# A change to a kernel

A Trainium2 kernel in raw Bass. Each change is traced through the code before it is run; then its result is given, and at the end why.

## The inputs

From the reference program:

~~~python
kernel_name = 'mk_gnn_ffn_d2_gnn_r8_2bf898'
~~~

The reference program's inputs, by name, type and shape:

~~~text
x: float32 [6250, 256]
src: int32 [106250]
dst: int32 [106250]
edge_attr_3: float32 [106250, 3]
L0_gnn_W: float32 [256, 256]
L0_gnn_a_src: float32 [8, 32]
L0_gnn_a_dst: float32 [8, 32]
L0_gnn_edge_W: float32 [256, 3]
L0_gnn_edge_b: float32 [256]
L0_gnn_bias: float32 [256]
L0_ffn_W_fx: float32 [256, 512]
L0_ffn_b_fx: float32 [512]
L0_ffn_W_x: float32 [256, 512]
L0_ffn_b_x: float32 [512]
L0_ffn_W_slice: float32 [64, 64]
L0_ffn_b_slice: float32 [64]
L0_ffn_W_q: float32 [64, 64]
L0_ffn_W_k: float32 [64, 64]
L0_ffn_W_v: float32 [64, 64]
L0_ffn_W_out: float32 [512, 256]
L0_ffn_b_out: float32 [256]
L0_ffn_temperature: float32 [1, 8, 1, 1]
L1_gnn_W_u: float32 [8, 256]
L1_gnn_b_u: float32 [8]
L1_gnn_W_v: float32 [8, 256]
L1_ffn_Wr: float32 [256, 8]
L1_ffn_br: float32 [8]
L1_ffn_ln_g: float32 [8, 256]
L1_ffn_ln_b: float32 [8, 256]
L1_ffn_W1: float32 [8, 256, 1024]
L1_ffn_b1: float32 [8, 1024]
L1_ffn_W2: float32 [8, 1024, 256]
L1_ffn_b2: float32 [8, 256]
~~~

## The kernel

This version passes the check below. Parts that the changes do not touch are left out, as marked.

~~~python
import numpy as np
import concourse.bass as bass
from concourse import mybir
from contextlib import ExitStack
F32 = mybir.dt.float32
BF16 = mybir.dt.bfloat16
I32 = mybir.dt.int32
ALU = mybir.AluOpType
ACT = mybir.ActivationFunctionType
AX = mybir.AxisListType.X
N = 6250
E = 106250
D = 256
H = 8
HD = D // H
P = 125
NT = N // P
EP = E // P
Q = 128
QT = -(-N // Q)
NPAD = QT * Q
QL = N - (QT - 1) * Q
C = 4
WIN = 8
CLOG, WLOG = 2, 3
# ... lines 26 to 32 stand in the diff
LN_EPS = 1e-5
G = 64
FH = 8
X = 8
HID = 1024
MT = 106
# ... lines 39 to 41 left out
class Chain:
    def __init__(self, eng, sem, base=0):
        self.eng, self.sem, self.base, self.n = eng, sem, base, 0
    def link(self, ins, wait=True):
        ins.then_inc(self.sem, 1)
        self.n += 1
        if wait:
            self.wait()
    def wait(self, n=None):
        self.eng.wait_ge(self.sem, self.base + (self.n if n is None else n))
    def enter(self, i, k):
        self.outer, self.k, self.n0 = self.base, k, self.n
        self.base, self.n = self.base + self.n + i * k, 0
# ... lines 55 to 60 stand in the diff
    shape[axis] = n
    return a.broadcast_to(shape)
def peeled(eng, n, body):
    body(0, True)
    with eng.Fori(1, n) as u:
        body(u, False)
class Mem:
# ... lines 68 to 70 left out
    def clear(self):
        if self.sems:
            self.nc.clear_and_free_semaphores(self.sems)
            self.nc.all_engine_barrier()
    def sb(self, name, shape, dt=F32):
        return self.stack.enter_context(self.nc.sbuf_tensor(name, shape, dt))
    def ps(self, name, shape, dt=F32):
        return self.stack.enter_context(self.nc.psum_tensor(name, shape, dt))
    def sem(self, name):
# ... lines 80 to 93 left out
    def variance(self, v, ch, done, ts=slice(None)):
# ... lines 95 to 103 left out
    def scales(self, v, ch, done, ts=slice(None)):
# ... lines 105 to 107 left out
def sort_nodes(nc, K, ins, dr):
    with ExitStack() as stack:
        m = Mem(nc, stack)
        J, R, RB, W, GT, PG, B = 2, 10, 5, 10, 10, 5, 2
        EJ = EP // J
# ... lines 113 to 119 stand in the diff
        attrw = m.sb("p_attrw", [P, EP, 3])
        rec = m.sb("p_rec", [P, EP, 4])
# ... lines 122 to 136 left out
        zrow = m.sb("p_zrow", [NPAD - N, RX])
# ... lines 138 to 173 left out
        pH = [m.ps(f"o_pH{r}", [P, 512]) for r in range(2)]
# ... lines 175 to 192 left out
        xn_ok = m.sem("o_xn_ok"); t_ok = m.sem("o_t_ok"); xnT_ok = m.sem("o_xnT_ok"); h_ok = m.sem("o_h_ok")
        row_ok = m.sem("o_row_ok"); row_out = [m.sem(f"o_row_out{j}") for j in range(RB)]
        rows0 = dr["rows0"][0:N, :].rearrange("(p t) c -> p t c", t=NT)
        own0 = dr["own0"][0:N, :].rearrange("(p t) c -> p t c", t=NT)
        UR = 3
        cols = [(a, min(a + 8, NT)) for a in range(0, NT, 8)]
        lanes = (slice(0, PF), slice(PF, P))
        with nc.Block() as block:
            @block.sync
            def _(sp):
# ... lines 203 to 211 left out
                sp.wait_ge(consts, 2)
                sp.dma_start(dr["rec"][E:E + WIN * C, :].rearrange("(o e) c -> o (e c)", o=1).bitcast(F32), zrow[0:1, 0:4 * WIN * C]).then_inc(rec_out, 16)
                sp.dma_start(dr["rows0"][N:NPAD, :], zrow[:, 0:RW]).then_inc(misc_out, 16)
                sp.dma_start(dr["own0"][N:NPAD, :], zrow[:]).then_inc(misc_out, 16)
                sp.dma_start(dr["rows1"][N:NPAD, :], zrow[:, 0:RW]).then_inc(misc_out, 16)
                def kept(u):
# ... lines 218 to 230 stand in the diff
                    sp.wait_ge(row_out[j], 64 * (NT // RB))
                sp.wait_ge(rec_out, 48)
                sp.wait_ge(misc_out, 48)
                sp.wait_ge(x_out, 32)
            @block.gpsimd
            def _(pool):
# ... lines 237 to 242 left out
                pool.iota(spare[:], pattern=[[3, QT]], base=CMAX, channel_multiplier=0, allow_small_or_imprecise_dtypes=True)
                pool.iota(padc[:], pattern=[[0, 1]], base=N - QL, channel_multiplier=1, allow_small_or_imprecise_dtypes=True)
                pool.memset(following[:], float(E))
                pool.memset(lastp[:], 1.0)
                pool.memset(K["ident"][:], 0.0)
# ... lines 248 to 253 stand in the diff
                                   pattern=[[-1, 128]], channel_multiplier=1)
                pool.affine_select(out=K["tri"][:], in_=K["tri"][:], compare_op=ALU.is_gt, fill=0.0, base=0,
                                   pattern=[[1, 128]], channel_multiplier=-1)
                pool.affine_select(out=padc[:], in_=padc[:], compare_op=ALU.is_ge, fill=0.0, base=-QL, pattern=[[0, 1]],
# ... lines 258 to 264 stand in the diff
                pool.affine_select(out=amask[:], in_=amask[:], compare_op=ALU.is_ge, fill=0.0, base=HD - 1,
                                   pattern=[[HD, 4]], channel_multiplier=-1).then_inc(consts, 1)
                dview = ins["dst"].rearrange("(b e) -> b e", e=EJ)
                for t in range(NT):
                    if t % GT == 0:
                        pool.wait_ge(idx_ok, t // GT + 1)
                    if t >= R:
                        pool.wait_ge(used, t - R + 1)
                    pool.indirect_dma_start(out=drow[:, t % R, :], out_offset=None, in_=dview,
                                            in_offset=bass.IndirectOffsetOnAxis(ap=blk_i[:, t:t + 1], axis=0)
                                            ).then_inc(landed[t % R], 16)
# ... lines 276 to 278 left out
            def _(dve):
# ... lines 280 to 286 left out
                def count(t):
                    dve.wait_ge(landed[t % R], 16 * (t // R) + 16)
                    return v.tensor_scalar(drow[:, t % R, :], drow[:, t % R, :], node[:, t:t + 1], 0.0, ALU.is_lt, ALU.add, accum_out=cnt[:, t:t + 1]).then_inc(used, 1)
# ... lines 290 to 376 left out
                ch.link(v.tensor_scalar(diag[:], K["ident"][0:QT, 0:QT], dmax[:], float(C), ALU.mult, ALU.mult))
# ... lines 378 to 382 left out
                v.tensor_copy(K["end"][:], pC[:, 0, QT:QT + 1])
# ... lines 384 to 395 left out
            def _(act):
                s = nc.scalar
                act.dma_start(wn[:], ins["L0_gnn_W"].rearrange("(k p) i -> p k i", p=128)).then_inc(w_in, 16)
                for q, nm in enumerate(("L0_gnn_a_src", "L0_gnn_a_dst")):
# ... lines 400 to 405 stand in the diff
                s.activation(rstd[:], rstd[:], ACT.Sqrt).then_inc(sq, 1)
                act.wait_ge(rst, 1)
                def normed(u, r):
                    tc = bass.ds(W * u + r, 1)
                    s.activation(xn[:, r % 2, :], x[:, tc, :].rearrange("p a c -> p (a c)"), ACT.Identity,
                                 bias=nbias[:, tc], scale=rstd[:, tc]).then_inc(xn_ok, 1)
                def turned(u, r):
                    act.wait_ge(t_ok, W * u + (r + 1))
                    s.activation(xnT[:, r % 2, :, :], pT[r % 2][:, :, 0:P], ACT.Copy).then_inc(xnT_ok, 1)
                def rows(u, r, early):
                    act.wait_ge(h_ok, W * u + (r + 1))
# ... lines 417 to 423 stand in the diff
                            normed(u, r + 1)
                        turned(u, r)
                        if r > 0:
                            rows(u, r - 1, first and r - 1 < RB)
                    rows(u, W - 1, False)
# ... lines 429 to 431 left out
            def _(pe):
                t_ = nc.tensor
                bl = below[:].rearrange("p j (n t) -> p j t n", t=NT)
                pe.wait_ge(consts, 1)
# ... lines 436 to 499 left out
def windows(nc, K, ins, dr, m, dall, ew, recT, ew_in):
    T = lambda n: m.sem("x_" + n)
    GT = 7
# ... lines 503 to 507 left out
    more = m.sb("x_more", [Q, WIN * C, 4], I32)
# ... lines 509 to 542 left out
        def heads(g):
            eng.wait_ge(masked, g + 1)
            at = [place(GT * g + r) for r in mine]
            for r, (to, by) in zip(mine, at):
                piece(to, WIN * (GT * g + r), first3[who][g % 2])
            return at
# ... lines 549 to 552 left out
        before = heads(0)
# ... lines 554 to 559 left out
    with nc.Block() as block:
# ... lines 561 to 652 left out
        def _(sp):
            at = lambda ap: sp.value_load(ap, min_val=0, max_val=CMAX - WIN)
            to = at(K["end"][:])
            sp.wait_ge(tail_ok, 1)
            sp.dma_start(to_slots(to), flat(tailw[:])).then_inc(tail_out, 16)
# ... lines 658 to 661 left out
            with sp.Fori(0, QT - t0) as f:
                t = nc.s_assert_within(f + t0, 0, QT - 1)
                to = sp.value_load(K["dc"][0:1, bass.ds(t, 1)], min_val=0, max_val=CMAX + S3 * (QT - 1))
                sp.dma_start(dr["slots"][:, bass.ds(to, S3), :], chunks[:, bass.ds(WIN * t + S3, S3), :]).then_inc(mid_out, 16)
                sp.wait_ge(mid_out, 16 * f + 16)
                sp.sem_inc(pace, 1)
            with sp.Fori(0, count(sp)) as f:
                sp.wait_ge(more_ok, f + 1)
                sp.sem_inc(pace, 1)
                to = at(mdest[:])
                sp.dma_start(to_slots(to), flat(more[:])).then_inc(more_out, 16)
                sp.wait_ge(more_out, 16 * f + 16)
                sp.sem_inc(stored, 1)
def graph(nc, K, ins, dr, layer):
    first_layer = layer == 0
# ... lines 677 to 709 stand in the diff
            sdst, norm, wr, raw = K["sdst"], K["norm1"], K["wr"], K["raw"]
            fin = m.sb(L + "fin", [Q, D])
            turned = m.sb(L + "turned", [128, 2, Q])
            pT = m.ps(L + "pT", [128, 2, 256])
            pG = m.ps(L + "pG", [Q, 512])
        S = lambda n: m.sem(L + n)
# ... lines 716 to 726 stand in the diff
        def by_tile(eng, body, end):
            def tile(t, lo, last):
                body(t, lo, True, False, False)
                with eng.Fori(lo + 1, last) as i:
                    body(t, i, False, False, False)
                body(t, last, False, True, isinstance(t, int) and t == QT - 1)
# ... lines 733 to 737 left out
        with nc.Block() as block:
            @block.sync
            def _(sp):
                n2 = groups(sp, K)
                def load(u, r):
                    sp.dma_start(recs[:, r, :], dr["slots"][:, bass.ds(4 * u + r, 1), :].rearrange("q a c -> q (a c)").bitcast(F32)).then_inc(rec_in[r], 16)
                def relay(u, r):
                    sp.wait_ge(rows_in[r], 16 * C * (u + 1))
                    sp.sem_inc(rows_ok, 1)
                for r in range(R):
                    load(0, r)
                if not first_layer:
                    sp.dma_start(wr[:], ins["L1_ffn_Wr"].rearrange("(k p) e -> p k e", p=128)).then_inc(wr_in, 16)
                with sp.Fori(0, n2 + (2 if first_layer else 1)) as u:
# ... lines 752 to 758 stand in the diff
                    for r in range(R):
                        sp.wait_ge(rec_in[r], 16 * (n2 + 3))
                        sp.sem_inc(pace, 1)
                else:
                    for r in range(R):
                        relay(n2 + 1, r)
            @block.gpsimd
            def _(pool):
                n2 = groups(pool, K)
                def gather(u, first):
                    for r in range(R):
                        pool.wait_ge(rec_in[r], 16 * u + 16)
                        pool.sem_inc(pace, 1)
                        if not first:
                            pool.wait_ge(msg_ok, 4 * (u - 1) + (r + 1))
# ... lines 774 to 782 left out
            def _(pe):
                t_ = nc.tensor
                n2 = groups(pe, K)
                def transpose(u, r):
                    first = isinstance(u, int) and u == 0 and r == 0
                    u, r = u + r // R, r % R
                    pe.wait_ge(rec_in[r], 16 * u + 16)
                    if not first:
# ... lines 791 to 828 stand in the diff
                    for k in range(2):
                        last = t_.transpose(pT[:, k, 0:Q], fin[:, k * 128:(k + 1) * 128], K["ident"][:])
# ... lines 831 to 839 left out
                def body(t, i, opens, closes, ends):
# ... lines 841 to 862 stand in the diff
                    pe.sem_inc(turn_ok, 1)
                    pe.wait_ge(wr_in, 16)
                    by_tile(pe, body, end)
# ... lines 866 to 881 stand in the diff
                    s.activation(row_of(xk[:, bass.ds(t, 1), :]), fin[:], ACT.Copy).then_inc(moved, 1)
                def flip(t):
                    act.wait_ge(turn_ok, t + 2)
                    act.sem_inc(pace, 1)
                    s.activation(turned[:], pT[:, :, 0:Q], ACT.Copy).then_inc(turned_ok, 1)
                def keep(t):
                    act.wait_ge(routed, t + 2)
# ... lines 889 to 941 stand in the diff
                        flip(QT - 1)
                        keep(QT - 1)
                by_tile(act, body, end)
# ... lines 945 to 985 stand in the diff
                        dve.wait_ge(moved, t + 1)
# ... lines 987 to 1040 stand in the diff
    with eng.Fori(1, n - 1) as u:
        body(u, False, False)
    body(n - 1, False, True)
def slice_ffn(nc, K, ins, dr):
    with ExitStack() as stack:
# ... lines 1046 to 1054 left out
        w_in = m.sem("f_w_in")
# ... lines 1056 to 1060 left out
        with ExitStack() as s2:
            m2 = Mem(nc, s2)
            T = lambda n: m2.sem("f0_" + n)
# ... lines 1064 to 1086 left out
        with ExitStack() as s2:
            m2 = Mem(nc, s2)
            T = lambda n: m2.sem("f1_" + n)
            XB, W = 6, 6
# ... lines 1091 to 1095 left out
            den = m2.sb("f1_den", [Q, 2, FH])
# ... lines 1097 to 1103 left out
            with nc.Block() as block:
                @block.tensor
                def _(pe):
# ... lines 1107 to 1123 left out
                    def group(u, first, last_group):
                        for r in range(W + 1 if last_group else W):
# ... lines 1126 to 1130 left out
                            ends = last_group and r == W
# ... lines 1132 to 1159 left out
                    def keep(u, r):
                        t = W * u + r
                        act.wait_ge(s_ok, t + 1)
                        act.sem_inc(pace, 1)
                        s.activation(swT[:, :, bass.ds(t, 1), :].rearrange("p k a c -> p (k a) c"), pS[:, :, 0:Q], ACT.Copy).then_inc(swT_ok, 1)
# ... lines 1165 to 1329 left out
        with ExitStack() as s2:
            m2 = Mem(nc, s2)
            T = lambda n: m2.sem("f3_" + n)
            wuv = m2.sb("f3_wuv", [128, 2, 2 * H])
            bu = m2.sb("f3_bu", [Q, 2 * H])
            xnT = m2.sb("f3_xnT", [128, 2, 2, Q])
            RB, PB, GT, LAG = 8, 4, 7, 10
            row = m2.sb("f3_row", [Q, RB, RW])
            pY = [m2.ps(f"f3_pY{b}", [Q, 512]) for b in range(PB)]
            pT = [m2.ps(f"f3_pT{b}", [128, 2, 256]) for b in range(2)]
            pU = [m2.ps(f"f3_pU{b}", [Q, 512]) for b in range(2)]
            w_in = T("w_in"); init = T("init"); y_ok = T("y_ok"); y_used = T("y_used"); vch = T("vch")
            tile_ok = T("tile_ok"); stats = T("stats"); sq = T("sq"); rst = T("rst"); xn_ok = T("xn_ok"); t_ok = T("t_ok"); xnT_ok = T("xnT_ok"); u_ok = T("u_ok")
            row_ok = T("row_ok"); row_out = [T(f"row_out{j}") for j in range(RB)]
            ng, last_slot = QT // GT, QT + LAG + 2
            with nc.Block() as block:
# ... lines 1346 to 1394 left out
                def _(act):
# ... lines 1396 to 1400 left out
                    def normed(t):
                        act.wait_ge(rst, t // GT + 1)
                        if t >= RB:
                            act.wait_ge(row_out[t % RB], 16 * (t // RB))
                        s.activation(row[:, t % RB, 0:D], x1[:, t, :], ACT.Identity, bias=norm.nbias[:, t:t + 1],
                                     scale=norm.rstd[:, t:t + 1]).then_inc(xn_ok, 1)
                    def turned(t):
# ... lines 1408 to 1410 left out
                        s.activation(xnT[:, t % 2, :, :], pT[t % 2][:, :, 0:Q], ACT.Copy).then_inc(xnT_ok, 1)
# ... lines 1412 to 1418 left out
                            turned(t - 1)
                @block.vector
# ... lines 1421 to 1426 stand in the diff
                        dve.wait_ge(y_used, t + 1)
                        norm.tile(v, t, x1[:, t:t + 1, :]).then_inc(tile_ok, 1)
# ... lines 1429 to 1435 stand in the diff
                            dve.wait_ge(sq, g + 1)
                            norm.scales(v, ch, rst, slice(g * GT, (g + 1) * GT))
# ... lines 1438 to 1446 left out
def experts(nc, K, ins, dr, out):
    with ExitStack() as stack:
# ... lines 1449 to 1460 left out
        with ExitStack() as s2:
            m2 = Mem(nc, s2)
            T = lambda n: m2.sem("e0_" + n)
            x3 = K["x"]
            xall = m2.sb("e0_xall", [Q, QT, XW])
            GT = 7
            norm1, wr, raw = K["norm1"], K["wr"], K["raw"][:, 1:1 + QT, :]
            scale = m2.sb("e0_scale", [Q, QT])
# ... lines 1469 to 1484 left out
            ends = m2.sb("e0_ends", [Q, X])
# ... lines 1486 to 1490 left out
            own = m2.sb("e0_own", [1, MT, X])
# ... lines 1492 to 1495 left out
            B = 4
# ... lines 1497 to 1663 left out
        with ExitStack() as s2:
# ... lines 1665 to 1678 left out
            HK = KC // 2
# ... lines 1680 to 1693 left out
            with nc.Block() as block:
# ... lines 1695 to 1746 left out
                def _(pe):
# ... lines 1748 to 1757 left out
                    def hidden(u, b):
                        t = 2 * u + b
                        early = isinstance(t, int) and t < 2
# ... lines 1761 to 1830 left out
                def _(dve):
                    v = nc.vector
                    dve.wait_ge(b_in, 16)
                    def keep(u, b):
                        t = 2 * u + b
                        dve.wait_ge(x_in[b], 16 * u + 16)
                        if not (isinstance(u, int) and u == 0):
                            dve.sem_inc(pace, 1)
                        tc = bass.ds(t, 1)
                        v.tensor_copy(goal[:, b:b + 1], xs[:, b, D:D + 1])
                        v.tensor_tensor(wsec[:, b:b + 1], xs[:, b, D + 2:D + 3], second[:, tc], ALU.mult).then_inc(wch, 1)
                        dve.wait_ge(wch, t + 1)
                        if not (isinstance(t, int) and t == 0):
                            dve.sem_inc(pace, 1)
                        v.scalar_tensor_tensor(wgt[:, b:b + 1], xs[:, b, D + 1:D + 2], first_of[:, tc], wsec[:, b:b + 1], ALU.mult, ALU.add).then_inc(kept, 1)
                        v.tensor_copy(at[b][:], lst[:, bass.ds(t + 2, 1)]).then_inc(at_ok, 1)
                    def group(u, first, last_group):
                        for b in range(2):
# ... lines 1849 to 1854 left out
                            v.tensor_tensor(ys[:, b, :], pY[b][:], flat(b2[:, bass.ds(e, 1), :]), ALU.add).then_inc(sch, 1)
# ... lines 1856 to 1859 left out
                            if not last_group:
                                dve.wait_ge(ys_ok, t + 1)
                                dve.sem_inc(pace, 1)
                                keep(u + 1, b)
                    for b in range(2):
                        v.tensor_copy(at[b][:], lst[:, b:b + 1]).then_inc(at_ok, 1)
                    keep(0, 0)
                    keep(0, 1)
                    pairs_of_tiles(dve, last_pair(dve), group)
def layouts(inputs):
    T = np.ascontiguousarray
    return {
        "L0_gnn_WT": T(np.asarray(inputs["L0_gnn_W"]).T),
        "L0_gnn_edge_WT": T(np.asarray(inputs["L0_gnn_edge_W"]).T),
        "L1_gnn_WuT": T(np.asarray(inputs["L1_gnn_W_u"]).T),
        "L1_gnn_WvT": T(np.asarray(inputs["L1_gnn_W_v"]).T),
        "L0_ffn_WxT": T(np.asarray(inputs["L0_ffn_W_x"]).T),
    }
def program(nc, ins, out):
    with ExitStack() as stack:
        m = Mem(nc, stack)
        K = {"ident": m.sb("k_ident", [128, 128]), "tri": m.sb("k_tri", [128, 128]), "ones": m.sb("k_ones", [128, 128]),
# ... lines 1882 to 1884 left out
        def scratch(name, shape, dt=F32):
# ... lines 1886 to 1892 left out
        K["sdst"] = m.sb("k_sdst", [Q, QT, H])
# ... lines 1894 to 1924 left out
~~~

## The check

Each version is built for the chip and then run in the instruction-level simulator with its race detector on. The run must end, and the outputs must be finite and agree with the reference within bounds. A version can fail by a data race, a semaphore race, a deadlock, NaN or inf, wrong values, a read of memory that it has not written, or a refusal by the build. The simulator fills memory that was never written with NaN and refuses most reads of bytes that still belong to an earlier tile.

## Change 1, to the kernel above

~~~diff
--- before.py
+++ after.py
@@ -26,7 +26,9 @@
 REC = 4 * C
 NB = 64
 RW = D + 2 * H
-RX = RW + D
+MW = D + H
+OW = RW + H
+RX = OW + D
 CMAX = (E // C + 3 * QT + 6 * WIN) // 4 * 4
 WMAX = (E // (WIN * C) + 2 * QT + 8) // 4 * 4
 BIG = 1e30
@@ -55,6 +57,9 @@
     def leave(self, times):
         assert self.n == self.k, (self.n, self.k)
         self.base, self.n = self.outer, self.n0 + times * self.k
+def take(eng, sem):
+    eng.wait_ge(sem, 1)
+    eng.sem_inc(sem, -1)
 def over(ap, axis, n):
     a = ap.unsqueeze(axis)
     shape = list(a.shape)
@@ -113,7 +118,7 @@
         OHW = NT * NB
         PF = P // 16 * 16
         x = m.sb("p_x", [P, NT, D])
-        row = m.sb("p_row", [P, RB, RW])
+        row = m.sb("p_row", [P, RB, OW])
         norm = Norm(m, "p")
         wx = m.sb("p_wx", [128, 2, D + 2 * H])
         srcw = m.sb("p_srcw", [P, EP], I32)
@@ -218,13 +223,13 @@
                     for r in range(W):
                         sp.wait_ge(row_ok, W * u + (r + 1))
                         for l in lanes:
-                            sp.dma_start(rows0[l, bass.ds(W * u + r, 1), :].rearrange("p a c -> p (a c)"), row[l, r % RB, :]).then_inc(row_out[r % RB], 16)
-                            sp.dma_start(own0[l, bass.ds(W * u + r, 1), 0:RW].rearrange("p a c -> p (a c)"), row[l, r % RB, :]).then_inc(row_out[r % RB], 16)
+                            sp.dma_start(rows0[l, bass.ds(W * u + r, 1), :].rearrange("p a c -> p (a c)"), row[l, r % RB, 0:RW]).then_inc(row_out[r % RB], 16)
+                            sp.dma_start(own0[l, bass.ds(W * u + r, 1), 0:OW].rearrange("p a c -> p (a c)"), row[l, r % RB, :]).then_inc(row_out[r % RB], 16)
                 with sp.Fori(0, UR) as u:
                     kept(u)
                 sp.wait_ge(x_in, 32)
                 for l in lanes:
-                    sp.dma_start(own0[l, :, RW:RX], x[l, :, :]).then_inc(x_out, 16)
+                    sp.dma_start(own0[l, :, OW:RX], x[l, :, :]).then_inc(x_out, 16)
                 with sp.Fori(UR, NT // W) as u:
                     kept(u)
                 for j in range(RB):
@@ -248,6 +253,7 @@
                 pool.memset(K["tri"][:], 1.0)
                 pool.memset(K["ones"][:], 1.0)
                 pool.memset(amask[:], 1.0)
+                pool.memset(row[:], 1.0)
                 pool.memset(zrow[:], 0.0).then_inc(consts, 1)
                 pool.wait_ge(consts, 1)
                 pool.affine_select(out=K["ident"][:], in_=K["ident"][:], compare_op=ALU.not_equal, fill=1.0, base=0,
@@ -258,7 +264,7 @@
                                    channel_multiplier=1)
                 pool.affine_select(out=lastp[:], in_=lastp[:], compare_op=ALU.is_ge, fill=0.0, base=1 - QT, pattern=[[0, 1]],
                                    channel_multiplier=1)
-                pool.memset(zrow[:, D:D + H], -BIG)
+                pool.memset(zrow[:, MW:RW], -BIG)
                 pool.affine_select(out=amask[:], in_=amask[:], compare_op=ALU.is_ge, fill=0.0, base=0,
                                    pattern=[[-HD, 4]], channel_multiplier=1).then_inc(consts, 1)
                 pool.wait_ge(consts, 2)
@@ -400,6 +406,7 @@
                     act.dma_start(aa[:, :, q:q + 1], ins[nm].rearrange("h (d o) -> (h d) o", o=1).rearrange("(k p) o -> p k o", p=128), allow_slow_non_contiguous=True).then_inc(w_in, 16)
                 act.dma_start(wx[:, :, 0:D], ins["L0_gnn_WT"].rearrange("(k p) o -> p k o", p=128), allow_slow_non_contiguous=True).then_inc(w_in, 16)
                 act.wait_ge(w_in, 64)
+                act.wait_ge(consts, 1)
                 act.wait_ge(wa_ok, 1)
                 s.activation(wx[:, :, D:D + 2 * H], pW[:, :, 0:2 * H], ACT.Copy).then_inc(wx_ok, 1)
                 act.wait_ge(stats, 1)
@@ -417,7 +424,8 @@
                     if not early:
                         act.sem_inc(pace, 1)
                         act.wait_ge(row_out[r % RB], 64 * (W // RB) * u + 64 * (r // RB))
-                    s.activation(row[:, r % RB, :], pH[r % 2][:, 0:RW], ACT.Copy).then_inc(row_ok, 1)
+                    s.activation(row[:, r % RB, 0:MW].rearrange("p (h w) -> p h w", h=H)[:, :, 0:HD], pH[r % 2][:, 0:D].rearrange("p (h w) -> p h w", h=H), ACT.Copy)
+                    s.activation(row[:, r % RB, MW:OW], pH[r % 2][:, D:RW], ACT.Copy).then_inc(row_ok, 1)
                 def group(u, first, last_group):
                     for r in range(W):
                         if r < W - 1 or not last_group:
@@ -677,33 +685,31 @@
     vscale = layer == 1
     rows_d, xk = dr[f"rows{layer}"], K["x"]
     L = f"g{layer}_"
-    MW = D + H
     with ExitStack() as stack:
         m = Mem(nc, stack)
         if first_layer:
             dall = m.sb(L + "dall", [Q, QT, RX])
             ew = m.sb(L + "ew", [128, C, D])
-            recT = m.sb(L + "recT", [128, 2, Q])
+            recT = m.sb(L + "recT", [128, Q])
             ew_in = m.sem(L + "ew_in")
             with ExitStack() as s2:
                 windows(nc, K, ins, dr, Mem(nc, s2), dall, ew, recT, ew_in)
         R = 4
         recs = m.sb(L + "recs", [Q, R, REC])
         rows = m.sb(L + "rows", [Q, R, C, RW])
-        msg = m.sb(L + "msg", [Q, 2, C, MW])
-        al = m.sb(L + "al", [Q, 2, (C + 1) * H])
-        dd = m.sb(L + "dd", [Q, 2, (C + 1) * H])
-        cs = m.sb(L + "cs", [Q, 2, H])
-        accs = m.sb(L + "accs", [Q, MW])
+        msg = m.sb(L + "msg", [Q, 2 if first_layer else 1, C, MW])
+        al = m.sb(L + "al", [Q, (C + 1) * H])
+        mx = m.sb(L + "mx", [Q, H])
+        dd = m.sb(L + "dd", [Q, (C + 1) * H])
+        cs = m.sb(L + "cs", [Q, H])
+        accf = m.sb(L + "accf", [Q, MW])
         den = m.sb(L + "den", [Q, H])
-        if not vscale:
-            accf = m.sb(L + "accf", [Q, MW])
-        pA = m.ps(L + "pA", [Q, 2, 512])
+        pA = m.ps(L + "pA", [Q, 512])
         pp = m.ps(L + "pp", [Q, 512])
         if first_layer:
             LW = HD + 2
-            prod = m.sb(L + "prod", [Q, 2, C * H, LW])
-            pE = m.ps(L + "pE", [Q, 2, C * D])
+            prod = m.sb(L + "prod", [Q, C * H, LW])
+            pE = m.ps(L + "pE", [Q, C * D])
             pRT = m.ps(L + "pRT", [REC, 512])
             gb, norm = K["gb"], K["norm0"]
         else:
@@ -716,11 +722,11 @@
         rec_in = [S(f"rec_in{r}") for r in range(R)]; rows_in = [S(f"rows_in{r}") for r in range(R)]
         rows_ok = S("rows_ok"); w_zero = S("w_zero"); pace = S("pace"); cch = S("cch"); fch = S("fch")
         recT_ps = S("recT_ps"); recT_ok = S("recT_ok"); enc_ok = S("enc_ok"); enc_free = S("enc_free"); lane_ok = S("lane_ok")
-        dd_ok = S("dd_ok"); pp_ok = S("pp_ok"); cs_ok = S("cs_ok"); msg_ok = S("msg_ok"); acc_ok = S("acc_ok"); agg_ok = S("agg_ok"); x_ok = S("x_ok")
+        dd_ok = S("dd_ok"); pp_ok = S("pp_ok"); cs_ok = S("cs_ok"); last_ok = S("last_ok"); acc_kept = S("acc_kept"); msg_ok = S("msg_ok"); acc_ok = S("acc_ok"); agg_ok = S("agg_ok"); x_ok = S("x_ok")
         wr_in = S("wr_in"); turn_ok = S("turn_ok"); turned_ok = S("turned_ok"); routed = S("routed"); kept = S("kept"); moved = S("moved")
         row_of = lambda ap: ap.rearrange("p a h -> p (a h)")
         by_head = lambda ap: ap.rearrange("p (h w) -> p h w" if first_layer else "p (w h) -> p h w", h=H)
-        by_chunk_head = lambda ap: ap.rearrange("p a c (h w) -> p (a c) h w" if first_layer else "p a c (w h) -> p (a c) h w", h=H)
+        sums = pA[:, 0:MW]
         def bounds(eng, t):
             return (eng.value_load(K["ct"][0:1, bass.ds(t, 1)], min_val=0, max_val=CMAX - 2 * WIN),
                     eng.value_load(K["lt"][0:1, bass.ds(t, 1)], min_val=2, max_val=CMAX - WIN))
@@ -752,7 +758,7 @@
                     for r in range(R):
                         relay(u, r)
                         if first_layer:
-                            sp.wait_ge(recT_ps, 4 * u + (r + 1))
+                            sp.wait_ge(recT_ok, 4 * u + (r + 1))
                             sp.sem_inc(pace, 1)
                         load(u + 1, r)
                 if first_layer:
@@ -791,38 +797,29 @@
                         pe.sem_inc(pace, 1)
                         pe.wait_ge(recT_ok, 4 * u + r)
                     t_.transpose(pRT[:, 0:Q], recs[:, r, :], K["ident"][:]).then_inc(recT_ps, 1)
-                def encode(i, b, early):
+                def encode(i, early):
                     pe.wait_ge(recT_ok, i + 1)
                     if not early:
                         pe.sem_inc(pace, 1)
-                        pe.wait_ge(enc_free, i - 1)
+                        pe.wait_ge(enc_free, i)
                     for c in range(0, C * D, 512):
-                        last = t_.matmul(pE[:, b, c:c + 512], recT[:, b, :], ew[:].rearrange("p c d -> p (c d)")[:, c:c + 512], start=True, stop=True)
+                        last = t_.matmul(pE[:, c:c + 512], recT[:], ew[:].rearrange("p c d -> p (c d)")[:, c:c + 512], start=True, stop=True)
                     last.then_inc(enc_ok, 1)
                 def aggregate(i, b):
                     pe.wait_ge(msg_ok, i + 1)
                     pe.sem_inc(pace, 1)
+                    if first_layer:
+                        pe.wait_ge(acc_ok, i + 1)
+                        pe.sem_inc(pace, 1)
                     for j in range(C):
-                        t_.matmul(pA[:, b, 0:MW], K["ident"][:], msg[:, b, j, :], start=(j == 0), stop=False)
-                    pe.wait_ge(acc_ok, i + 1)
-                    t_.matmul(pA[:, b, 0:MW], K["ident"][:], accs[:], start=False, stop=True).then_inc(agg_ok, 1)
+                        last = t_.matmul(sums, K["ident"][:], msg[:, b, j, :], start=False, stop=(j == C - 1), skip_group_check=True)
+                    last.then_inc(agg_ok, 1)
                 def group(u, first):
                     for r in range(R):
-                        i = 4 * u + r
-                        encode(i + 2, r % 2, False)
-                        transpose(u, r + 3)
-                        if not (first and r == 0):
-                            aggregate(i - 1, (r - 1) % 2)
-                def total(i):
-                    b2 = bass.ds(i % 2, 1)
-                    sums = row_of(pA[:, b2, 0:MW])
-                    pe.wait_ge(msg_ok, i + 1)
-                    pe.sem_inc(pace, 1)
-                    for j in range(C):
-                        t_.matmul(sums, K["ident"][:], row_of(msg[:, b2, j, :]), start=(j == 0), stop=False)
-                    pe.wait_ge(acc_ok, i + 1)
-                    pe.sem_inc(pace, 1)
-                    t_.matmul(sums, K["ident"][:], accs[:], start=False, stop=True).then_inc(agg_ok, 1)
+                        if not (first and r < 2):
+                            aggregate(4 * u + (r - 2), r % 2)
+                        encode(4 * u + (r + 1), False)
+                        transpose(u, r + 2)
                 def turn(t):
                     pe.wait_ge(x_ok, t + 1)
                     pe.sem_inc(pace, 1)
@@ -841,22 +838,21 @@
                     before = closes and not (isinstance(t, int) and t == 0)
                     if before:
                         turn(t - 1)
-                    total(i)
+                    aggregate(i, 0)
                     if before:
                         route(t - 1)
                 def end(i):
                     turn(QT - 1)
                     route(QT - 1)
                 pe.wait_ge(w_zero, 2)
-                t_.matmul(pA[:, 1, 0:MW], K["ident"][:], accs[:], start=True, stop=True).then_inc(agg_ok, 1)
+                t_.matmul(sums, K["ident"][:], accf[:], start=True, stop=True).then_inc(agg_ok, 1)
                 if first_layer:
                     pe.wait_ge(ew_in, 32 * C)
                     transpose(0, 0)
+                    encode(0, True)
                     transpose(0, 1)
-                    encode(0, 0, True)
-                    transpose(0, 2)
-                    encode(1, 1, True)
                     peeled(pe, n2 + 2, group)
+                    aggregate(4 * n2 + 6, 0)
                     aggregate(4 * n2 + 7, 1)
                 else:
                     t_.matmul(pG[:, 0:X], K["ident"][:], K["ident"][:, 0:X], start=True, stop=True).then_inc(routed, 1)
@@ -866,16 +862,25 @@
             @block.scalar
             def _(act):
                 s = nc.scalar
-                def record(i, b):
-                    act.wait_ge(recT_ps, i + 1)
-                    act.sem_inc(pace, 1)
-                    s.activation(row_of(recT[0:REC, b, :]) if not isinstance(b, int) else recT[0:REC, b, :], pRT[:, 0:Q], ACT.Copy).then_inc(recT_ok, 1)
-                def lanes(t, i):
-                    act.wait_ge(rows_ok, i + 1)
-                    act.sem_inc(pace, 1)
-                    to = prod[:, bass.ds(i % 2, 1), :, :].rearrange("p a (c h) w -> p (a c) h w", h=H)
-                    s.activation(to[:, :, :, HD], rows[:, bass.ds(i % R, 1), :, D:D + H].rearrange("p a c w -> p (a c) w"), ACT.Copy)
-                    s.activation(to[:, :, :, HD + 1], over(row_of(dall[:, bass.ds(t, 1), D + H:RW]), 1, C), ACT.Copy).then_inc(lane_ok, 1)
+                def record():
+                    take(act, recT_ps)
+                    s.activation(recT[0:REC, :], pRT[:, 0:Q], ACT.Copy).then_inc(recT_ok, 1)
+                def lanes(t, i, opens):
+                    to = prod[:].rearrange("p (c h) w -> p c h w", h=H)
+                    if opens:
+                        s.activation(to[:, :, :, HD + 1], over(row_of(dall[:, bass.ds(t, 1), RW:OW]), 1, C), ACT.Copy)
+                    take(act, rows_ok)
+                    s.activation(to[:, :, :, HD], rows[:, bass.ds(i % R, 1), :, MW:RW].rearrange("p a c w -> p (a c) w"), ACT.Copy).then_inc(lane_ok, 1)
+                def clear(keeps):
+                    take(act, agg_ok)
+                    if keeps and first_layer:
+                        s.activation(accf[:], sums, ACT.Copy).then_inc(acc_kept, 1)
+                    elif keeps:
+                        s.activation(accf[:], sums, ACT.Copy)
+                    s.activation(sums, sums, ACT.Copy, scale=0.0).then_inc(acc_ok, 1)
+                def keep_last():
+                    take(act, agg_ok)
+                    s.activation(accf[:], sums, ACT.Copy).then_inc(last_ok, 1)
                 def move(t):
                     act.wait_ge(x_ok, t + 1)
                     act.sem_inc(pace, 1)
@@ -889,53 +894,39 @@
                     act.sem_inc(pace, 1)
                     s.activation(row_of(raw[:, bass.ds(t + 1, 1), :]), pG[:, 0:X], ACT.Copy).then_inc(kept, 1)
                 def body(t, i, opens, closes, ends):
-                    b2 = bass.ds(i % 2, 1)
+                    start = isinstance(t, int) and t == 0
+                    if first_layer:
+                        record()
+                    take(act, dd_ok)
+                    s.activation(al[:, C * H:], mx[:], ACT.Copy)
+                    if not opens:
+                        s.activation(cs[:], dd[:, C * H:], ACT.Exp).then_inc(cs_ok, 1)
+                    s.activation(pp[:, 0:C * H], dd[:, 0:C * H], ACT.Exp).then_inc(pp_ok, 1)
+                    if opens:
+                        clear(not start)
+                    elif first_layer:
+                        take(act, cs_ok)
+                        take(act, agg_ok)
+                        of = by_head(sums)
+                        for h in range(H):
+                            last = s.activation(of[:, h, :], of[:, h, :], ACT.Copy, scale=cs[:, h:h + 1])
+                        last.then_inc(acc_ok, 1)
                     if first_layer and not ends:
-                        lanes(t + 1 if closes else t, i + 1)
-                    act.wait_ge(dd_ok, i + 1)
-                    act.sem_inc(pace, 1)
-                    if vscale and not (isinstance(i, int) and i == 0):
-                        act.wait_ge(agg_ok, i)
-                        act.sem_inc(pace, 1)
-                    d_ = row_of(dd[:, b2, :])
-                    s.activation(by_chunk_head(msg[:, b2, :, :])[:, :, :, HD], d_[:, 0:C * H].rearrange("p (c h) -> p c h", h=H), ACT.Exp)
-                    if vscale and opens:
-                        s.activation(row_of(cs[:, b2, :]), d_[:, 0:H], ACT.Copy, scale=0.0)
-                    elif vscale:
-                        s.activation(row_of(cs[:, b2, :]), d_[:, C * H:], ACT.Exp)
-                    s.activation(pp[:, 0:C * H], d_[:, 0:C * H], ACT.Exp).then_inc(pp_ok, 1)
-                    if first_layer:
-                        record(i + 3, bass.ds((i + 1) % 2, 1))
-                    if vscale:
-                        if closes and not (isinstance(t, int) and t == 0):
-                            move(t - 1)
-                            flip(t - 1)
-                        if opens and not (isinstance(t, int) and t == 0):
-                            keep(t - 2)
-                        return
-                    act.wait_ge(agg_ok, i + 1)
-                    act.sem_inc(pace, 1)
-                    of, to = row_of(pA[:, bass.ds((i + 1) % 2, 1), 0:MW]), accs[:]
-                    if opens:
-                        s.activation(accf[:], of, ACT.Copy).then_inc(cs_ok, 1)
-                        s.activation(to, of, ACT.Copy, scale=0.0).then_inc(acc_ok, 1)
-                    else:
-                        s.activation(cs[:, 0, :], d_[:, C * H:], ACT.Exp).then_inc(cs_ok, 1)
-                        act.wait_ge(cs_ok, i + 1)
-                        act.sem_inc(pace, 1)
-                        of, to = by_head(of), by_head(to)
-                        for h in range(H):
-                            last = s.activation(to[:, h, :], of[:, h, :], ACT.Copy, scale=cs[:, 0, h:h + 1])
-                        last.then_inc(acc_ok, 1)
+                        lanes(t + 1 if closes else t, i + 1, closes)
+                    if vscale and closes and not start:
+                        move(t - 1)
+                        flip(t - 1)
+                    if vscale and opens and not start:
+                        keep(t - 2)
                 if first_layer:
                     act.wait_ge(w_zero, 2)
-                    record(0, 0)
-                    record(1, 1)
-                    record(2, 0)
-                    lanes(0, 0)
+                    record()
+                    record()
+                    lanes(0, 0, True)
                 if vscale:
                     act.sem_inc(moved, 1)
                 def end(i):
+                    keep_last()
                     if vscale:
                         keep(QT - 2)
                         move(QT - 1)
@@ -945,41 +936,39 @@
             @block.vector
             def _(dve):
                 v = nc.vector
-                NL = 3
                 v.memset(al[:], 0.0).then_inc(w_zero, 1)
-                v.memset(accs[:], 0.0).then_inc(w_zero, 1)
+                v.memset(accf[:], 0.0).then_inc(w_zero, 1)
                 dve.wait_ge(w_zero, 2)
                 heads = lambda ap: ap.rearrange("p (c h) -> p c h", h=H)
-                def products(t, i):
-                    dve.wait_ge(enc_ok, i + 1)
-                    dve.sem_inc(pace, 1)
-                    b2 = bass.ds(i % 2, 1)
-                    to = prod[:, b2, :, 0:HD].rearrange("p a (c h) w -> p (a c) h w", h=H)
-                    v.scalar_tensor_tensor(to, row_of(pE[:, b2, :]).rearrange("p (c h w) -> p c h w", c=C, h=H), 0.0,
-                                           over(by_head(row_of(dall[:, bass.ds(t, 1), 0:D])), 1, C), ALU.max, ALU.mult).then_inc(enc_free, 1)
+                def products(t):
+                    take(dve, enc_ok)
+                    to = prod[:, :, 0:HD].rearrange("p (c h) w -> p c h w", h=H)
+                    own = by_head(row_of(dall[:, bass.ds(t, 1), 0:MW]))[:, :, 0:HD]
+                    v.scalar_tensor_tensor(to, pE[:].rearrange("p (c h w) -> p c h w", c=C, h=H), 0.0, over(own, 1, C), ALU.max, ALU.mult).then_inc(cch, 1)
+                def released():
+                    dve.wait_ge(cch, 1)
+                    dve.sem_inc(enc_free, 1)
                 def messages(i):
-                    b2, b4 = bass.ds(i % 2, 1), bass.ds(i % R, 1)
-                    dve.wait_ge(pp_ok, i + 1)
-                    dve.sem_inc(pace, 1)
+                    rs = rows[:, bass.ds(i % R, 1), :, 0:MW]
                     if first_layer:
-                        to, of, by = by_chunk_head(msg[:, b2, :, :])[:, :, :, 0:HD], by_chunk_head(rows[:, b4, :, 0:D]), over(heads(pp[:, 0:C * H]), 3, HD)
+                        to, of = (ap.rearrange("p a c (h w) -> p (a c) h w", h=H) for ap in (msg[:, bass.ds(i % 2, 1), :, :], rs))
+                        by = over(heads(pp[:, 0:C * H]), 3, HD + 1)
                     else:
-                        chans = lambda ap: ap.rearrange("p a c (w h) -> p (a c) w h", h=H)
-                        to, of, by = chans(msg[:, b2, :, 0:D]), chans(rows[:, b4, :, 0:D]), over(heads(pp[:, 0:C * H]), 2, HD)
+                        to, of = (ap.rearrange("p a c (w h) -> p (a c) w h", h=H) for ap in (msg[:], rs))
+                        by = over(heads(pp[:, 0:C * H]), 2, HD + 1)
                     v.tensor_tensor(to, of, by, ALU.mult).then_inc(msg_ok, 1)
-                def rescale(i):
-                    dve.wait_ge(agg_ok, i + 1)
-                    dve.sem_inc(pace, 1)
-                    of = by_head(row_of(pA[:, bass.ds((i + 1) % 2, 1), 0:MW]))
-                    v.tensor_tensor(by_head(accs[:]), of, over(row_of(cs[:, bass.ds(i % 2, 1), :]), 2, HD + 1), ALU.mult).then_inc(acc_ok, 1)
-                def finish(t, got):
+                def rescale():
+                    take(dve, agg_ok)
+                    take(dve, cs_ok)
+                    v.tensor_tensor(by_head(sums), by_head(sums), over(cs[:], 2, HD + 1), ALU.mult)
+                def finish(t):
                     fc = Chain(dve, fch, (5 if first_layer else 4) * t)
-                    fc.link(v.tensor_scalar(den[:], by_head(got)[:, :, HD], 1e-10, None, ALU.max))
+                    fc.link(v.tensor_scalar(den[:], by_head(accf[:])[:, :, HD], 1e-10, None, ALU.max))
                     fc.link(v.reciprocal(den[:], den[:]))
                     if first_layer:
                         to = row_of(xk[:, bass.ds(t, 1), :])
-                        fc.link(v.tensor_tensor(by_head(to), by_head(got)[:, :, 0:HD], over(den[:], 2, HD), ALU.mult))
-                        fc.link(v.tensor_tensor(to, to, row_of(dall[:, bass.ds(t, 1), RW:RX]), ALU.add))
+                        fc.link(v.tensor_tensor(by_head(to), by_head(accf[:])[:, :, 0:HD], over(den[:], 2, HD), ALU.mult))
+                        fc.link(v.tensor_tensor(to, to, row_of(dall[:, bass.ds(t, 1), OW:RX]), ALU.add))
                         fc.link(v.tensor_tensor(to, to, gb[:], ALU.add))
                         norm.tile(v, t, xk[:, bass.ds(t, 1), :]).then_inc(x_ok, 1)
                     else:
@@ -987,54 +976,51 @@
                         dve.sem_inc(pace, 1)
                         dve.wait_ge(turn_ok, t + 1)
                         dve.sem_inc(pace, 1)
-                        fc.link(v.tensor_tensor(heads(fin[:]), heads(got[:, 0:D]), over(den[:], 1, HD), ALU.mult))
+                        fc.link(v.tensor_tensor(heads(fin[:]), heads(accf[:, 0:D]), over(den[:], 1, HD), ALU.mult))
                         fc.link(v.tensor_tensor(fin[:], fin[:], row_of(xk[:, bass.ds(t, 1), :]), ALU.add))
                         norm.tile(v, t, fin[:].unsqueeze(1)).then_inc(x_ok, 1)
                 def body(t, i, opens, closes, ends):
-                    start = isinstance(i, int) and i == 0
-                    b2, o2 = bass.ds(i % 2, 1), bass.ds((i + 1) % 2, 1)
-                    ch = Chain(dve, cch, i * NL)
-                    alb = row_of(al[:, b2, :])
-                    mnb = row_of(al[:, o2, C * H:])
-                    sc = alb[:, 0:C * H]
+                    start = isinstance(t, int) and t == 0
+                    sc = al[:, 0:C * H]
                     if first_layer:
-                        dve.wait_ge(lane_ok, i + 1)
-                        dve.sem_inc(pace, 1)
-                        dve.wait_ge(enc_free, i + 1)
-                        dve.sem_inc(pace, 1)
-                        ch.link(v.reduce_sum(sc, prod[:, b2, :, :].rearrange("p a g w -> p (a g) w"), axis=AX), wait=False)
+                        ch = Chain(dve, cch, 1)
+                        take(dve, lane_ok)
+                        ch.link(v.reduce_sum(sc, prod[:], axis=AX))
                     else:
-                        dve.wait_ge(rows_ok, i + 1)
-                        dve.sem_inc(pace, 1)
-                        ch.link(v.tensor_tensor(heads(sc), rows[:, bass.ds(i % R, 1), :, D:D + H].rearrange("p a c w -> p (a c) w"),
-                                                over(row_of(sdst[:, bass.ds(t, 1), :]), 1, C), ALU.add), wait=False)
-                    ch.wait()
+                        ch = Chain(dve, cch)
+                        take(dve, rows_ok)
+                        ch.link(v.tensor_tensor(heads(sc), rows[:, bass.ds(i % R, 1), :, MW:RW].rearrange("p a c w -> p (a c) w"),
+                                                over(row_of(sdst[:, bass.ds(t, 1), :]), 1, C), ALU.add))
                     ch.link(v.scalar_tensor_tensor(sc, sc, 0.2, sc, ALU.mult, ALU.max))
                     n = C if opens else C + 1
-                    ch.link(v.reduce_max(mnb, alb[:, 0:n * H].rearrange("p (c h) -> p h c", h=H), axis=AX))
-                    v.tensor_tensor(heads(row_of(dd[:, b2, :])[:, 0:n * H]), heads(alb[:, 0:n * H]), over(mnb, 1, n), ALU.subtract).then_inc(dd_ok, 1)
-                    assert ch.n == NL, ch.n
-                    if vscale and not start:
-                        rescale(i - 1)
-                    if not vscale and closes and not (isinstance(t, int) and t == 0):
-                        dve.wait_ge(cs_ok, i)
-                        dve.sem_inc(pace, 1)
-                        finish(t - 1, accf[:])
-                    if first_layer and not ends:
-                        products(t + 1 if closes else t, i + 1)
+                    ch.link(v.reduce_max(mx[:], al[:, 0:n * H].rearrange("p (c h) -> p h c", h=H), axis=AX))
+                    v.tensor_tensor(heads(dd[:, 0:n * H]), heads(al[:, 0:n * H]), over(mx[:], 1, n), ALU.subtract).then_inc(dd_ok, 1)
+                    dve.sem_inc(cch, -(ch.base + ch.n))
+                    if first_layer:
+                        if closes and not start:
+                            take(dve, acc_kept)
+                            finish(t - 1)
+                        if not ends:
+                            products(t + 1 if closes else t)
+                        take(dve, pp_ok)
+                        messages(i)
+                        if not ends:
+                            released()
+                        return
+                    if opens:
+                        take(dve, acc_ok)
+                    else:
+                        rescale()
+                    take(dve, pp_ok)
                     messages(i)
-                    if vscale and opens and not start:
-                        dve.wait_ge(agg_ok, i + 1)
-                        dve.sem_inc(pace, 1)
-                        finish(t - 1, row_of(pA[:, o2, 0:MW]))
+                    if opens and not start:
+                        finish(t - 1)
                 def end(i):
-                    if vscale:
-                        rescale(i)
-                    dve.wait_ge(agg_ok, i + 2)
-                    dve.sem_inc(pace, 1)
-                    finish(QT - 1, row_of(pA[:, bass.ds(i % 2, 1), 0:MW]))
+                    take(dve, last_ok)
+                    finish(QT - 1)
                 if first_layer:
-                    products(0, 0)
+                    products(0)
+                    released()
                 by_tile(dve, body, end)
 def paired(eng, n, body):
     body(0, True, False)
@@ -1421,6 +1407,7 @@
                 def _(dve):
                     v = nc.vector
                     ch = Chain(dve, vch)
+                    v.memset(row[:, :, D:MW], 1.0)
                     def update(t):
                         dve.wait_ge(y_ok, t + 1)
                         v.tensor_tensor(x1[:, t, :], x1[:, t, :], pY[t % PB][:, 0:D], ALU.add).then_inc(y_used, 1)
@@ -1429,7 +1416,7 @@
                     def ready(t):
                         dve.wait_ge(u_ok, t + 1)
                         v.tensor_copy(K["sdst"][:, t, :], pU[t % 2][:, H:2 * H])
-                        v.tensor_tensor(row[:, t % RB, D:RW], pU[t % 2][:, 0:2 * H], bu[:], ALU.add).then_inc(row_ok, 1)
+                        v.tensor_tensor(row[:, t % RB, MW:RW], pU[t % 2][:, 0:H], bu[:, 0:H], ALU.add).then_inc(row_ok, 1)
                     for p in range(last_slot):
                         g = (p - GT - 2) // GT
                         if p >= GT + 2 and (p - GT - 2) % GT == 0 and g < ng:
~~~

### Trace

1. Hunks in order.
   - Constants: MW=264, RW=272, OW=280, RX=536.
   - `take` added: wait for 1, then add -1.
   - `p_row` widens to OW, and the stores to rows0/own0 change columns.
   - Pool memsets `row`, and the -BIG columns of `zrow` move to MW:RW.
   - ACT waits `consts` and writes `row` in two parts.
   - graph: `recT`, `al`, `dd`, `cs`, `prod`, `pE`, `pA` become single. `mx`, `last_ok` and `acc_kept` are new, and `accs` goes.
   - SP waits `recT_ok` in place of `recT_ps`.
   - The PE encode/aggregate/transposition schedule changes, with sums kept in one PSUM bank.
   - ACT and DVE bodies are rewritten around `take`.
   - slice_ffn: `row[:, :, D:MW]` is set to 1.0, and scores move to MW:RW.

2. Row layout, layer 0. Columns 0:264 hold 8 heads of 33, where column 32 of each head is 1.0 from `pool.memset(row[:], 1.0)`. That memset precedes the `zrow` memset that increments `consts`, and each Q7 core does its share of one before the other. `act.wait_ge(consts, 1)` orders ACT's writes after it. SP reads follow `row_ok`, incremented by the second ACT copy, and ACT is strict FIFO. MW:OW takes the 16 score columns of `pH[:, D:RW]`. `own0` gets 0:280 and then x at 280:536, which is 256 columns. Closed.

3. Row layout, layer 1. The order is (w h), so w=32 is columns 256:264, exactly D:MW. The memset is earlier on the vector queue than the `ready` that increments `row_ok`. Pad rows carry 0 in the ones column and -BIG at MW:RW. Closed.

4. Layer 0, transpositions and encodes. Let j=4u+r. PE issues aggregate(j-2), encode(j+1), transpose(j+2).
   - Before the loop: transposes 0 and 1, encode 0. The total is 4n2+10 transposes. ACT records 2 before the loop and 4n2+8 in bodies, which agrees.
   - Could record(e+1) overwrite `recT` under encode(e)? transpose(e+1) is after encode(e) on PE, matmuls complete in program order (the Trainium skill's TensorE page), and record takes `recT_ps` of transpose(e+1). Closed.
   - `pRT`: transpose(e+1) waits `recT_ok` >= e+1, so record(e) is done.
   - `recs`: SP waits `recT_ok` >= 4u+r+1 and also `rows_in`. Closed.

5. `enc_free`. encode(e) waits for e. `released` runs once before the bodies and after 4n2+7 of them, giving 4n2+8. The last encode, 4n2+8, waits exactly that. `enc_ok` ends one higher than its takes, which holds nobody.

6. DVE chain. products leaves `cch`=1. With base 1 the links wait for 2, 3, 4, then -4 returns it to 0. products(i+1) makes it 1 again and `released` waits for 1. In layer 1, base 0 runs to 3, then -3. Closed.

7. Deadlock in layer 0? Body 0 of ACT needs transpose(2) (j=0), dd(0) and the initial `agg_ok`. PE at j=0 needs `recT_ok`>=2 and `enc_free`>=1, both from before the bodies. Middle body i: ACT waits for aggregate(i-1), issued at j=i+1, which needs `msg_ok` and `acc_ok` of i, both from body i-1. The encode(i+1) and transpose(i+2) ahead of it need only work of body i-1. Last body 4n2+7 needs aggregate(4n2+6), placed after the loop. No cycle.

8. Small buffers.
   - `msg` slot i%2 in layer 0: messages(i) follows pp_ok(i), which ACT issues after the body i-1 take of aggregate(i-2). Closed.
   - `dd`, `mx`, `al`: DVE's next writes follow `take(dve, pp_ok)`. The exp that increments it is last after the `al` copy and the `cs` exp.
   - `pp`: ACT rewrites it after dd_ok(i), later on the DVE queue than messages(i-1). Its bank is not shared.
   - `prod`: lanes(i+1) follows dd_ok(i), so reduce_sum is done. products follows that reduction's wait.

9. In-place PSUM sums. The initial `start=True` matmul of zeros sets the bits of columns 0:264. ACT and VectorE writes leave the bits alone (PSUM page of the Trainium skill), so every later `start=False` matmul adds onto the rescaled or zeroed data. `pA` has a bank to itself, so no other start=True clears it. PE waits for `acc_ok` in layer 0. In layer 1 it waits for `msg_ok`, which follows the DVE rescale or the taken `acc_ok`. Closed.

10. `accf`. In layer 0 the copy of tile t-1 is made at tile t's opening and read at its closing after `acc_kept`. The next copy follows a later dd_ok. In layer 1 finish(t-1) follows the `acc_ok` take, and its chain ends before the next dd. Closed for middle tiles.

11. Who takes `agg_ok`? In layer 0 only ACT: 4n2+8 bodies plus `keep_last`, against 1+4n2+8 increments. In layer 1 two engines take it: ACT in `clear` (opening bodies) and `keep_last`, DVE in `rescale` (all others). The total agrees, but can one steal the other's token?
   - Opening body k: ACT reaches `clear` only after dd_ok(k), which DVE issues after its own take in body k-1. DVE's take in body k+1 follows `take(dve, acc_ok)` of body k, which follows ACT's decrement. Ordered.
   - Last body, say i=M, closing tile QT-1: DVE issues dd_ok(M), and only then `rescale()`: `take(dve, agg_ok)`, meant for aggregate(M-1). ACT takes dd_ok(M), issues the `al` copy, cs exp and pp exp, then `move(QT-2)` (waits `x_ok` >= QT-1) and `flip(QT-2)` (waits `turn_ok` >= QT), then `end`: `keep_last()` with `take(act, agg_ok)`, meant for aggregate(M).

12. Does anything in `move` or `flip` wait on DVE's decrement? `x_ok` QT-1 comes from finish(QT-2) in the opening body of tile QT-1, before dd(M). `turn_ok` comes from PE's `turn(t - 1)`, issued before `aggregate(i, 0)` of body M and waiting on `x_ok`. Neither needs rescale(M) or msg_ok(M). `last_ok` is incremented only after the take in question, and `keep(QT-2)` stands after `keep_last()`. Nothing orders them.

13. Values: aggregate(M-1) raises `agg_ok` to 1. DVE waits for >= 1 and adds -1; ACT, unordered with it, waits for the same >= 1. ACT's wait can be met by aggregate(M-1)'s increment before DVE subtracts. Then `accf` would copy sums without the last chunk. On a usual schedule DVE arrives first, since ACT has several activations to issue, so values may come out right. A detector of semaphore order still sees a wait that two increments can meet and a decrement unordered with it. In layer 0 the same `keep_last` is harmless because ACT alone takes.

14. Space: the graph buffers mostly shrink. PSUM in layer 0 is `pA` 1 bank, `pp` 1, `pE` 2, `pRT` 1. Operands: rescale has one PSUM input and messages has one (`pp`). No refusal seen.

15. Weighing. Layouts, layer 0 counts and the PSUM accumulation close. The one open place is `keep_last` in layer 1, where `take(act, agg_ok)` is unordered with the last `take(dve, agg_ok)`. The missing order is in the program on every schedule, though the bad copy would occur only on some. The forecast is a semaphore race on `agg_ok`. Should the checker not track it, the version would probably pass.

Verdict before the run: it fails with a semaphore race (chance of passing: 30 in 100).

### Result

The version was refused by the build.

~~~text
AssertionError: scalar_tensor_tensor: in1 lowers to [[26264, 128], [0, 4], [33, 8], [1, 32]], which has 3 free dimensions of more than one element; the compiler back end takes at most two besides the partition dimension (contiguous dimensions merge: slice or rearrange the operand so that they do, or issue one scalar_tensor_tensor per outer index) (the compiler back end: "ScalarTensorTensor instruction requires 2D or 3D inputs")
  line 1887, in program: graph(nc, K, ins, dr, 0)
  line 936, in graph: @block.vector
  line 1022, in _: products(0)
  line 947, in products: v.scalar_tensor_tensor(to, pE[:].rearrange("p (c h w) -> p c h w", c=C, h=H), 0.0, over(own, 1, C), ALU.max, ALU.mult).then_inc(cch, 1)
~~~

## Trying a fix

The message rejects `in1` of the `scalar_tensor_tensor` in `products(0)`. `own` slices 32 of every 33 columns (`0:HD` of a head), leaving [33, 8], [1, 32]; `over(own, 1, C)` adds [0, 4]. These three free dimensions cannot merge; two are allowed. Before, the 32-column heads merged. The line taking `[:, :, 0:HD]` from `0:MW` set it off. A repair must keep the ones columns yet drop the chunk dimension: one instruction per chunk, the last incrementing `cch`. The other printed `scalar_tensor_tensor` in `graph` has flat operands. The refusal also hides the open place of steps 11 to 13: layer 1's `keep_last` may take `agg_ok` before DVE's last `rescale`. A wait for `msg_ok` at `i + 1`, incremented after that take, supplies the order.

~~~diff
--- before.py
+++ after.py
@@ -927,4 +927,6 @@
                     act.sem_inc(moved, 1)
                 def end(i):
+                    act.wait_ge(msg_ok, i + 1)
+                    act.sem_inc(pace, 1)
                     keep_last()
                     if vscale:
@@ -943,7 +945,9 @@
                 def products(t):
                     take(dve, enc_ok)
-                    to = prod[:, :, 0:HD].rearrange("p (c h) w -> p c h w", h=H)
+                    part = lambda c: pE[:, c * D:(c + 1) * D].rearrange("p (h w) -> p h w", h=H)
                     own = by_head(row_of(dall[:, bass.ds(t, 1), 0:MW]))[:, :, 0:HD]
-                    v.scalar_tensor_tensor(to, pE[:].rearrange("p (c h w) -> p c h w", c=C, h=H), 0.0, over(own, 1, C), ALU.max, ALU.mult).then_inc(cch, 1)
+                    for c in range(C):
+                        last = v.scalar_tensor_tensor(prod[:, c * H:(c + 1) * H, 0:HD], part(c), 0.0, own, ALU.max, ALU.mult)
+                    last.then_inc(cch, 1)
                 def released():
                     dve.wait_ge(cch, 1)
~~~

Each chunk's operands now have at most two free dimensions, and `cch` still rises by one after all four. `enc_free` therefore still follows every read of `pE`. The new ACT wait follows the last `pp_ok`, which is all that the last messages need from ACT, so no cycle arises. The risks are another operand refused later in the build, the left-out `end` index, and how the detector treats decrements in `take`. Chance of passing: 66 in 100.

The patched version passed the check.

The run confirms that four instructions, each with at most two free dimensions, cure the refused operand; the patched version was not run on a chip. "must ... drop the chunk dimension" is too strong: the message also allows operands rearranged so that dimensions merge. "all that the last messages need from ACT" omits `cs_ok`, raised earlier. The `msg_ok` hunk was not tested alone; its `i + 1` rests on left-out lines. One instruction became four; no overlap is given up.

## Why change 1 failed

The limit of two free dimensions for `scalar_tensor_tensor` comes from the message. Heads 32 columns apart kept the old operand within it.

The second rule is for `take`: where one increment raises a semaphore to 1 and alone can meet the waits of two engines that take from it, the wait of one take must come after the decrement of the other. Layer 1 previously waited for rising counts of `agg_ok`, such as `i + 2`, which an earlier increment could not satisfy. No run tested that fault alone.

On a chip. The build refuses this version, so no program exists and nothing reaches a chip.

The trace in hindsight. Step 14 went wrong: "Operands: rescale has one PSUM input and messages has one (`pp`). No refusal seen." It counted PSUM inputs only and never lowered the views. Step 2 had already stated "8 heads of 33", and step 6 followed `products` for its semaphore alone. Step 15 then called `keep_last` in layer 1 "the one open place", which was false: the operand of `products` was open too, and the forecast of a semaphore race named the wrong failure. Writing `over(own, 1, C)` as step and count pairs would have shown the extra dimension. The limit of two was not printed before the result, but the operand that gained a dimension was.

The race of steps 11 to 13 was not run, since the build stopped first. The reasoning of those steps holds in the printed code. The patched version orders the two takes, so its pass does not show whether the check would have reported the race.

To carry over. When a change pads each group of a row (here 32 columns to 33), write every sliced and broadcast operand of `scalar_tensor_tensor` as step and count pairs, merge what is contiguous, and check that at most two free dims remain.
